# A change to a kernel

A Trainium2 kernel in raw Bass. Each change is traced through the code before it is run; then its result is given, and at the end why.

## The inputs

From the reference program:

~~~python
kernel_name = 'mk_prb_d4_jaxref_r8_1af2cd'
~~~

The reference program's inputs, by name, type and shape:

~~~text
L0_attn_x: float32 [8, 256, 128]
L0_attn_norm_w: float32 [128]
L0_attn_A_w: float32 [128, 128]
L0_attn_A_b: float32 [128]
L0_attn_B_w: float32 [128, 128]
L0_attn_C_w: float32 [128, 128]
L0_attn_D_w: float32 [128, 128]
L0_attn_out_w: float32 [128, 128]
L0_attn_out_b: float32 [128]
L0_ffn_gate_w: float32 [128, 8]
L0_ffn_Wg: float32 [8, 128, 352]
L0_ffn_Wu: float32 [8, 128, 352]
L0_ffn_Wd: float32 [8, 352, 128]
L0_ffn_Sg: float32 [128, 176]
L0_ffn_Su: float32 [128, 176]
L0_ffn_Sd: float32 [176, 128]
L1_attn_W_write: float32 [128, 128]
L1_attn_W_read: float32 [128, 128]
L1_attn_W_alpha: float32 [1, 128]
L1_attn_W_beta: float32 [1, 128]
L1_attn_A_log: float32 [1]
L1_attn_dt_bias: float32 [1]
L1_ffn_wqkv: float32 [2, 128, 1536]
L1_ffn_q_scale: float32 [2, 64]
L1_ffn_k_scale: float32 [2, 64]
L1_ffn_wo: float32 [2, 512, 128]
L1_ffn_ln_g: float32 [2, 128]
L1_ffn_ln_b: float32 [2, 128]
L1_ffn_w1: float32 [2, 128, 682]
L1_ffn_b1: float32 [2, 682]
L1_ffn_w2: float32 [2, 341, 128]
L1_ffn_b2: float32 [2, 128]
L2_attn_Wc_down: float32 [128, 64]
L2_attn_Wq_up: float32 [64, 128]
L2_attn_Wkv_up: float32 [64, 16]
L2_attn_Wc_proj: float32 [128, 128]
L2_ffn_Wqkv: float32 [6, 128, 3072]
L2_ffn_q_scale: float32 [6, 64]
L2_ffn_k_scale: float32 [6, 64]
L2_ffn_Wo: float32 [6, 1024, 128]
L2_ffn_ln_g: float32 [6, 128]
L2_ffn_ln_b: float32 [6, 128]
L2_ffn_W1: float32 [6, 128, 682]
L2_ffn_b1: float32 [6, 682]
L2_ffn_W2: float32 [6, 341, 128]
L2_ffn_b2: float32 [6, 128]
L3_attn_gamma: float32 [128]
L3_attn_beta: float32 [128]
L3_attn_Wq: float32 [128, 128]
L3_attn_Wk: float32 [128, 128]
L3_attn_Wv: float32 [128, 128]
L3_attn_Wr: float32 [128, 128]
L3_attn_u_bias: float32 [16, 8]
L3_attn_v_bias: float32 [16, 8]
L3_attn_Wo: float32 [128, 128]
L3_attn_bo: float32 [128]
L3_attn_rel_pos_emb: float32 [1251, 128]
L3_ffn_gate_w: float32 [128, 8]
L3_ffn_gate_up_w: float32 [8, 128, 512]
L3_ffn_down_w: float32 [8, 256, 128]
~~~

## The kernel

This version passes the check below. Parts that the changes do not touch are left out, as marked.

~~~python
from contextlib import ExitStack
import numpy as np
import concourse.bass as bass
from concourse import mybir
from concourse.alu_op_type import AluOpType as ALU
F32 = mybir.dt.float32
ACT = mybir.ActivationFunctionType
AX = mybir.AxisListType
P = 128
BATCH, LEN, DIM = 8, 256, 128
TOK = BATCH * LEN
BANK = 512
CH = TOK // BANK
TILES = TOK // P
# ... lines 15 to 19 left out
        self.psum = ctx.enter_context(nc.psum_tensor("psum", [P, 8, BANK], F32))
# ... lines 21 to 29 left out
        self.nc, self.core = core.nc, core
# ... lines 31 to 40 left out
    def sem(self, name):
        if name not in self.sems:
            self.sems[name] = self.ctx.enter_context(self.nc.semaphore(f"{self.tag}_{name}"))
        return self.sems[name]
# ... lines 45 to 55 left out
def cols(i, width, size=None):
    return bass.ds(i * width, size or width)
def over(ap, *dims):
    return bass.AP(ap.tensor, ap.offset, [list(ap.ap[0])] + [list(d) for d in dims])
def load(core, names):
    nc, psum = core.nc, core.psum
    with Stage(core) as st:
        sem = st.sem
        bufs = [(core.keep(n, list(core.dram[n].shape)), core.dram[n]) for n in names]
        rows = st.sb("rows", [P, TILES, P])
# ... lines 66 to 98 left out
def store_stream(core, src, out):
    nc, psum = core.nc, core.psum
    with Stage(core) as st:
        sem = st.sem
        rows = st.sb("rows", [P, TILES, P])
        with st.block() as block:
# ... lines 105 to 116 left out
            def _(sp):
                for c in range(CH):
                    sp.wait_ge(sem("copied"), c + 1)
                    dst = out.rearrange("(t p) d -> p t d", p=P)[:, 4 * c:4 * c + 4, :]
                    sp.dma_start(dst, rows[:, 4 * c:4 * c + 4, :]).then_inc(sem("stored"), 16)
                sp.wait_ge(sem("stored"), 16 * CH)
        st.clear()
def norm_programs(core, st, src, dst, eps, gain=None, bias=None, shift=False):
    nc, psum = core.nc, core.psum
    sem = st.sem
# ... lines 127 to 206 left out
def layernorm(core, src, dst, eps, gain=None, bias=None):
# ... lines 208 to 220 left out
def gated_scan(core):
    nc, psum = core.nc, core.psum
    with Stage(core) as st:
        sem = st.sem
# ... lines 225 to 232 left out
        with st.block() as block:
# ... lines 234 to 258 left out
            def _(pe):
# ... lines 260 to 270 left out
                def project_out(g):
                    pe.wait_ge(sem("gated"), g + 1)
                    pe.matmul(psum[:, g, :], w[:, 4, :], h[:, g % 2, :], start=True, stop=True).then_inc(sem("out"), 1)
# ... lines 274 to 284 left out
            def _(dve):
# ... lines 286 to 301 left out
                for g in range(CH):
# ... lines 303 to 309 left out
                    for b in range(BANK // LEN):
                        dve.tensor_tensor_scan(part[:, g, cols(b, LEN)], a[:, g % 2, cols(b, LEN)],
                                               db[:, g % 2, cols(b, LEN)], 0.0, ALU.mult, ALU.add).then_inc(sem("scanned"), 1)
# ... lines 313 to 321 left out
def experts(core, level, n_exp, hidden, softmax_first, shared):
    nc, psum, dram = core.nc, core.psum, core.dram
    nic = hidden // P
    wg_d, wu_d, wd_d = (dram[f"{level}_{n}"] for n in ("wg", "wu", "wd"))
    with Stage(core) as st:
        sem = st.sem
        gate_w = core.c[level + "_gate"]
        E = n_exp
        logits = st.sb("logits", [P, TILES, E])
        comb = st.sb("comb", [P, TILES, E])
        top = st.sb("top", [P, TILES])
# ... lines 333 to 337 left out
        mine = (lambda t: t[:, :, :].unsqueeze(3).to_broadcast([P, TILES, E, E]))
        with st.block() as block:
# ... lines 340 to 350 left out
            def _(dve):
# ... lines 352 to 359 left out
                dve.tensor_tensor(comb[:, :, :], logits[:, :, :],
                                  over(top[:, :], [1, TILES], [0, E]), ALU.subtract).then_inc(sem("less_top"), 1)
# ... lines 362 to 390 left out
            def _(sp):
                sp.wait_ge(sem("combT"), 1)
                sp.dma_start(core.comb_d, combT[:, :]).then_inc(sem("stored"), 16)
                sp.wait_ge(sem("stored"), 16)
        st.clear()
    with Stage(core) as st:
        sem = st.sem
# ... lines 398 to 404 left out
        def run(block, jobs, weigh, first):
# ... lines 406 to 408 left out
            def _(pe):
# ... lines 410 to 413 left out
                def up(k):
# ... lines 415 to 422 left out
                    if weigh:
                        pe.wait_ge(sem("weighed"), units.index((j, buf, c)) + 1)
# ... lines 425 to 521 left out
def delta_rule(core):
    nc, psum = core.nc, core.psum
    C = 64
    NC = BANK // C
    NT = BANK // P
    with Stage(core) as st:
        sem = st.sem
        wide = lambda n: st.sb(n, [P, NT, P])
        flat = lambda t: t[:, :, :].rearrange("p t n -> p (t n)")
        bank = lambda i: psum[:, i, :].rearrange("p (t n) -> p t n", t=NT)
# ... lines 532 to 534 left out
        LT, T, N, TD, ND, TO, NO, intraT = (wide(n) for n in ("LT", "T", "N", "TD", "ND", "TO", "NO", "intraT"))
# ... lines 536 to 538 left out
        S = st.sb("S", [P, 2, P])
# ... lines 540 to 551 left out
        with nc.Fori(0, CH) as g:
            with st.block() as block:
# ... lines 554 to 572 left out
                    act.activation(flat(N), psum[:, 6, :], ACT.Copy).then_inc(sem("N"), 1)
# ... lines 574 to 617 left out
                    pe.wait_ge(sem("N"), 1)
# ... lines 619 to 678 left out
                def _(dve):
# ... lines 680 to 683 left out
                    dve.tensor_scalar(flat(z), psum[:, 2, :], dt_bias, None, ALU.add).then_inc(sem("z"), 1)
# ... lines 685 to 698 left out
                    dve.scalar_tensor_tensor(flat(z), flat(z), 0.0, flat(soft), ALU.max, ALU.add).then_inc(sem("softplus"), 1)
# ... lines 700 to 702 left out
                    dve.tensor_tensor_scan(flat(cum), core.c["reset"][:, :], flat(z), 0.0, ALU.mult, ALU.add).then_inc(sem("cum"), 1)
# ... lines 704 to 713 left out
                    dve.tensor_tensor(flat(LT).rearrange("p (t n) -> p t n", t=NT), bank(3),
                                      over(core.c["chunk_mask"][:, :], [0, NT], [1, P]), ALU.add).then_inc(sem("masked"), 1)
# ... lines 716 to 730 left out
                    dve.tensor_tensor(X1[:, :, :], TD[:, :, :], ident4, ALU.add).then_inc(sem("X1"), 1)
                    dve.wait_ge(sem("N"), 1)
# ... lines 733 to 737 left out
                    def plus(buf, b, old, name, wait):
                        dve.wait_ge(sem(wait), 1)
                        dve.tensor_tensor(flat(buf), psum[:, b, :], flat(old), ALU.add).then_inc(sem(name), 1)
# ... lines 741 to 747 left out
                    dve.tensor_tensor(Z1[:, :, :], bank(5), ident4, ALU.add).then_inc(sem("Z1_kept"), 1)
# ... lines 749 to 753 left out
                    for c in range(4):
# ... lines 755 to 763 left out
                        for b in range(2):
# ... lines 765 to 770 left out
                            else:
                                dve.wait_ge(sem("state"), 2 * (c - 1) + b + 1)
                                dve.scalar_tensor_tensor(S[:, b, :], S[:, b, :], end, psum[:, 6 + b, 0:P],
                                                         ALU.mult, ALU.add).then_inc(sem("state"), 1)
# ... lines 775 to 777 left out
                    dve.tensor_tensor(flat(z), core.x[:, cols(g, BANK)], x_g, ALU.add).then_inc(sem("residual"), 1)
                    dve.wait_ge(sem("residual"), 1)
                    dve.wait_ge(sem("projected"), 1)
                    dve.tensor_tensor(core.x[:, cols(g, BANK)], psum[:, 0, :], flat(z), ALU.add).then_inc(sem("done"), 1)
            st.clear()
def mlp(core, w, prefetch):
    psum = core.psum
    with Stage(core) as st:
        sem = st.sem
# ... lines 787 to 792 left out
        with st.block() as block:
# ... lines 794 to 829 left out
                                   bias=w["cols"][:, nic + ic:nic + ic + 1]).then_inc(sem("gelu"), 1)
                    if ic == 0 and c + 1 < CH:
                        add_bias(act, c + 1)
            def residual(dve, c):
                dve.wait_ge(sem("down"), (c + 1) * nic)
                y = core.y[:, cols(c, BANK)]
                dve.scalar_tensor_tensor(y, psum[:, 4 + c, :], w["cols"][:, 2 * nic:2 * nic + 1], y,
                                         ALU.add, ALU.add).then_inc(sem("out"), 1)
            @block.vector
            def _(dve):
                norm_vector(dve)
                for k, (c, ic) in enumerate(steps):
# ... lines 842 to 845 left out
                    dve.scalar_tensor_tensor(hid[:, k % 2, :], psum[:, 2 + k % 2, :], w["cols"][:, ic:ic + 1],
                                             gel[:, k % 2, :], ALU.add, ALU.mult).then_inc(sem("hidden"), 1)
# ... lines 848 to 851 left out
def local_attention(core, st, heads, window, wqkv, wo, tab, mask):
    nc, psum = core.nc, core.psum
    DH, W, KW = 64, window, 2 * window
    G = heads // 8
# ... lines 856 to 860 left out
    sem = st.sem
    units = [(b, g, t) for b in range(BATCH) for g in range(G) for t in range(2)]
    N = len(units)
    PER = 2 * G
    Q, K, V, TURN, SCORES, OUT = 0, 1, 2, 3, 4, 6
# ... lines 866 to 891 left out
    TL, XL, OL = 3, 5, 6
    turns = []
    for s in range(N + OL):
        at = {"q": s - TL, "k": s - TL, "out": s - OL}
# ... lines 896 to 901 left out
    def tensor(pe):
# ... lines 903 to 936 left out
        def scores(u):
            b, g, t = units[u]
            pe.wait_ge(sem("kT"), u + 1)
            for j in range(4):
                for w in range(NW):
                    for e in range(2):
                        rows = slice(DH * e, DH * e + DH)
                        mm = pe.matmul(psum[W * w:W * w + W, SCORES + e, cols(j, KW)],
                                       qT[rows, u % 2, j, cols(w, W)],
                                       kT[rows, (u // 2) % 2, j, t * P + W * w:t * P + W * w + KW],
                                       start=False, stop=True, skip_group_check=True)
            mm.then_inc(sem("scores"), 1)
        def weigh(u):
# ... lines 950 to 955 left out
            for j in range(4):
                for w in range(NW):
                    for e in range(2):
                        src = va if w % 2 == 1 else vb
                        at = (2 * j + e) * (DH + 1)
                        rows, key = slice(0, P), (2 * j + e) * P
                        if narrow:
                            at = ((w // 2) * 4 + j) * (DH + 1)
                            rows, key = slice(DH * e, DH * e + DH), j * P
                        mm = pe.matmul(psum[W * w:W * w + W, OUT + e, cols(j, DH + 1)],
                                       prT[rows, u % 2, key + W * w:key + W * w + W],
                                       src[rows, r, at:at + DH + 1],
# ... lines 968 to 975 left out
        def project_out(j):
            g = units[2 * j][1]
            pe.wait_ge(sem("oT"), 2 * j + 2)
            for i in range(4):
# ... lines 980 to 986 stand in the diff
                if b == 0:
                    pe.wait_ge(sem("first_shifted"), 2)
                else:
                    pe.wait_ge(sem("shifted"), 2 * b)
# ... lines 991 to 996 stand in the diff
                if s >= 1:
                    pe.wait_ge(sem("k_rotated"), s)
                project(s, 1, K, "k")
            if old and not narrow:
# ... lines 1001 to 1003 left out
            if new:
                if s >= 1:
                    pe.wait_ge(sem("v"), s)
                if s - OL >= 2:
                    pe.wait_ge(sem("added"), (s - OL) // 2)
# ... lines 1009 to 1016 left out
                    turn_k(s - TL)
            if old:
                weigh(s - XL)
            if turned:
# ... lines 1021 to 1031 stand in the diff
        return 2 if t == 1 else 1
    def sync(sp_):
        for u, (b, g, t) in enumerate(units):
            r = u % RING
            done = sem(f"vb{r}")
            sp_.wait_ge(sem("v"), u + 1)
            if u == 0:
                sp_.wait_ge(sem("v_ones"), 1)
                sp_.wait_ge(sem("v_zeros"), 1)
            if narrow:
                hw = VW // 2
                before = va[:, :, :].rearrange("p r n -> p (r n)")
                for e in range(2):
                    lo, hi = slice(DH * e, DH * e + W), slice(DH * e + W, DH * e + DH)
                    if t == 1:
                        sp_.dma_start(vb[lo, r, :], before[hi, r * VW - hw:r * VW + hw]).then_inc(done, 16)
                    else:
                        sp_.dma_start(vb[lo, r, hw:], va[hi, r, 0:hw]).then_inc(done, 16)
                    sp_.dma_start(vb[hi, r, :], va[lo, r, :]).then_inc(done, 16)
            else:
                if t == 1:
                    sp_.dma_start(vb[0:half, r, :], va[half:, r - 1, :]).then_inc(done, 16)
                sp_.dma_start(vb[half:, r, :], va[0:half, r, :]).then_inc(done, 16)
    def scalar(act):
# ... lines 1056 to 1102 left out
        def shift(b):
            if b >= 2:
                act.wait_ge(sem("v_in"), (b - 1) * PER)
# ... lines 1106 to 1126 left out
    def gpsimd(pool):
        pool.memset(kT[:, :, :, 0:W], 0.0).then_inc(sem("k_pad"), 1)
        pool.memset(va[:, :, :].rearrange("p r (h d) -> p r h d", d=DH + 1)[:, :, :, DH:], 1.0).then_inc(sem("v_ones"), 1)
        def add(u, kind, name):
            pool.wait_ge(sem(("q_rotated", "k_rotated")[kind]), u + 1)
            pool.tensor_tensor(cs[:, kind, u % 3, :], cs[:, kind, u % 3, :], sn[:, kind, u % 2, :],
                               ALU.add).then_inc(sem(name), 1)
        def newton(j):
# ... lines 1135 to 1139 left out
            pool.tensor_scalar(y.bitcast(I32), square_sum.bitcast(I32), -0.5, float(MAGIC), ALU.mult,
                               ALU.add).then_inc(sem("step"), 1)
            for i in range(3):
# ... lines 1143 to 1148 left out
                pool.tensor_scalar(product, product, -0.5, 1.5, ALU.mult, ALU.add).then_inc(sem("step"), 1)
# ... lines 1150 to 1171 left out
    def vector(dve):
# ... lines 1173 to 1176 left out
        for w in range(NW):
            rows = slice(W * w, W * w + W)
            for t in range(2):
                dve.tensor_copy(band[rows, t, :], mask[rows, W * w:W * w + KW]).then_inc(sem("band"), 1)
# ... lines 1181 to 1183 left out
        for rows, width in zeros:
            last = dve.memset(vb[rows, :, 0:width].rearrange("p (r t) n -> p r t n", t=2)[:, :, 0, :], 0.0)
        last.then_inc(sem("v_zeros"), 1)
        def rotate(u, kind, part):
            bank = (Q, K)[kind]
# ... lines 1189 to 1204 left out
        def norms(u, kind):
            dve.tensor_reduce(ss[:, (u // 2) % 2, u % 2, 8 * kind:8 * kind + 8], sq[:, kind, :].rearrange("p (h d) -> p h d", h=8),
                              AX.X, ALU.add).then_inc(sem(("q_summed", "k_summed")[kind]), 1)
        def bank_scores():
            return psum[:, SCORES:SCORES + 2, 0:4 * KW].rearrange("p e (j k) -> p j e k", j=4)
        def top(u):
            dve.wait_ge(sem("scores"), u + 1)
            dve.tensor_reduce(mx[:, u % 2, :].rearrange("p (j e) -> p j e", e=2), bank_scores(),
                              AX.X, ALU.max).then_inc(sem("max"), 1)
# ... lines 1214 to 1231 left out
        def add(j):
            y = core.y[:, cols(units[2 * j][0], LEN)]
            dve.wait_ge(sem("out"), j + 1)
            if j >= 1:
# ... lines 1236 to 1243 stand in the diff
                top(s - TL - 1)
# ... lines 1245 to 1250 stand in the diff
                norms(s, 0)
                rotate(s, 1, 0)
                rotate(s, 1, 1)
                norms(s, 1)
# ... lines 1255 to 1260 left out
    st.clear()
def relative_attention(core):
    nc, psum = core.nc, core.psum
    H, DH, ROW = 16, 8, 32
# ... lines 1265 to 1282 stand in the diff
            side[last_of[b, t] + WL + 1] += [("back", b, t)]
# ... lines 1284 to 1297 stand in the diff
                return sem({"v": "v_kept", "out": "done"}[kind]), i + 1
            return sem(kind + "_kept"), 2 * i + j + 1
        qu = st.sb("qu", [P, 2, 4, LEN])
        kS = st.sb("kS", [P, 2, 4, LEN])
        vp = st.sb("vp", [P, 2, 2, H, ROW])
# ... lines 1303 to 1309 left out
        wq = st.sb("wq", [P, H, ROW])
        wk = st.sb("wk", [P, H, ROW])
        w = core.c["l3_w"]
        wr = st.sb("wr", [P, H, ROW])
        rS = st.sb("rS", [P, 4, BANK])
        qv = st.sb("qv", [P, 2, 4, LEN])
        bias = st.sb("bias", [P, 4, 2])
        raw = st.sb("raw", [P, RAW, 4, W3])
        rel = st.sb("rel", [P, REL, 2, BANK])
# ... lines 1319 to 1327 stand in the diff
                bank_free(("q", b, i))
                for j in range(2):
                    mm = pe.matmul(psum[:, side_bank(("q", b, i)), cols(j, LEN)], wide_weights(wq, 2 * i + j),
                                   src[:, cols(b, LEN)], start=True, stop=True)
                mm.then_inc(sem("q_in"), 1)
            def key(b, i):
                bank_free(("k", b, i))
                for j in range(2):
                    mm = pe.matmul(psum[:, side_bank(("k", b, i)), cols(j, LEN)], wide_weights(wk, 2 * i + j),
                                   src[:, cols(b, LEN)], start=True, stop=True)
                mm.then_inc(sem("k_in"), 1)
            def value(b):
                bank_free(("v", b, 0))
                for s in range(2):
                    mm = pe.matmul(psum[:, side_bank(("v", b, 0)), cols(s, P)],
                                   src[:, bass.ds(b * LEN + s * P, P)], w[:, 2, :], start=True, stop=True)
                mm.then_inc(sem("v_in"), 1)
            def relative(u, j):
                b, t, hq = units[u]
                bank_free(("r", u, j))
                if j == 0:
                    pe.wait_ge(sem("q_kept"), 2 * b + 2)
                row = ROW * RAW_ORDER[j]
                pe.matmul(psum[:, side_bank(("r", u, j)), 0:W3], qv[row:row + ROW, b % 2, hq, cols(t, P)],
                          rS[row:row + ROW, hq, P - P * t:P - P * t + W3], start=True,
                          stop=True).then_inc(sem("product"), 1)
            def scores_free(n, c):
# ... lines 1355 to 1360 stand in the diff
            def score(n, c, e):
                b, t, hq = units[n]
                row = ROW * (2 * c + e)
                return pe.matmul(psum[:, SCORES + 2 * c + e, 0:LEN], qu[row:row + ROW, b % 2, hq, cols(t, P)],
                                 kS[row:row + ROW, b % 2, hq, :], start=True, stop=True, skip_group_check=True)
            def products(n, u, c):
# ... lines 1367 to 1369 left out
                for e in range(2):
                    if s_on:
                        mm = score(n, c, e)
                    if r_on:
                        relative(u, 2 * c + e)
# ... lines 1375 to 1383 left out
            def weigh(n):
# ... lines 1385 to 1390 left out
                for s in range(2):
                    for r in range(4):
                        c, e = divmod(r, 2)
                        mm = pe.matmul(psum[ROW * r:ROW * r + ROW, WEIGHED, cols(hq, P)], vp[:, b % 2, s, 4 * hq + r, :],
# ... lines 1395 to 1407 left out
            def project_out(b):
                bank_free(("out", b, 0))
                pe.wait_ge(sem("oT"), 2 * b + 2)
                pe.matmul(psum[:, side_bank(("out", b, 0)), 0:LEN], w[:, 4, :], oT[:, b % 2, :], start=True,
                          stop=True).then_inc(sem("out"), 1)
            pe.wait_ge(sem("weights"), 1)
            for i in range(4):
                pe.matmul(psum[:, SCORES + i, :], wide_weights(wr, i), core.c["l3_remb"][:, :], start=True,
                          stop=True).then_inc(sem("r_in"), 1)
            for n in range(FIRST, N + 8):
                u = n + AHEAD
                if u == 0:
                    pe.wait_ge(sem("rS"), 4)
                products(n, u, 0)
                if 0 <= n - XL < N:
# ... lines 1423 to 1428 left out
                for kind, i, j in side[n]:
# ... lines 1430 to 1439 left out
                    elif kind == "out":
                        project_out(i)
        def sync(sp_):
            sp_.wait_ge(sem("bias_zero"), 1)
            spread = core.dram["l3_cols"].rearrange("(q r d) c -> r d q c", q=4, r=4)
            for r in range(4):
                sp_.dma_start(bias[ROW * r:ROW * r + DH, :, :], spread[r, :, :, 0:2]).then_inc(sem("bias"), 16)
            def row(u):
                b, t = units[u][:2]
# ... lines 1449 to 1462 stand in the diff
                sp_.dma_start(rel[:, u % REL, :, :].rearrange("p e (c n) -> p (e c) n", c=2),
                              skew[:, 4 * k * W3:4 * (k + 1) * W3].rearrange("p (h n) -> p h n", h=4)[:, :, 0:LEN]
                              ).then_inc(sem(f"rel{u % REL}"), 16)
            for u in range(N + 1):
                if u < N:
                    store(u)
                if u >= 1:
                    fetch(u - 1)
# ... lines 1471 to 1477 stand in the diff
            def exps(n, i):
                act.wait_ge(sem("probs_turned"), 2 * n + i + 1)
                if n >= 2:
                    act.wait_ge(sem("weighed"), n - 1)
                act.activation(prT[:, n % 2, 4 * i:4 * i + 4, :], psum[:, TURN, :].rearrange("p (j n) -> p j n", j=4),
                               ACT.Exp, scale=scale).then_inc(sem("probs"), 1)
            def relative(u, j):
                dst, at = keep_raw(act, u, j)
                act.activation(dst, at, ACT.Copy).then_inc(sem("raw_act"), 1)
            for n in range(FIRST, N + 8):
                u = n + AHEAD
                r_on = 0 <= u < N
                if r_on:
                    relative(u, 0)
                if 0 <= n - XL < N:
# ... lines 1493 to 1499 stand in the diff
                    for t in range(2):
                        if n == last_of[b, t] + WL:
                            act.wait_ge(sem("weighed"), last_of[b, t] + 1)
                            if b >= 1:
                                act.wait_ge(sem("back"), 2 * b + t - 1)
                            act.activation(oA[:, t, :], psum[:, WEIGHED, :], ACT.Copy).then_inc(sem("oA"), 1)
                for task in side[n]:
                    kind, b, j = task
                    at = psum[:, side_bank(task), :]
                    if kind == "k":
                        act.wait_ge(sem("k_in"), 2 * b + j + 1)
                        if b >= 2:
                            act.wait_ge(sem("scores"), 2 * PER * (b - 1))
                        act.activation(kS[:, b % 2, 2 * j:2 * j + 2, :], at.rearrange("p (h n) -> p h n", n=LEN),
                                       ACT.Copy).then_inc(sem("k_kept"), 1)
                    elif kind == "v":
# ... lines 1516 to 1518 left out
                        if b >= 2:
                            act.wait_ge(sem("weighed"), PER * (b - 1))
# ... lines 1521 to 1537 left out
        def vector(dve):
            dve.memset(bias[:, :, :], 0.0).then_inc(sem("bias_zero"), 1)
            for wide in (wq, wk, wr):
                last = dve.memset(wide[:, :, :], 0.0)
            last.then_inc(sem("w_zero"), 1)
            dve.wait_ge(sem("w_zero"), 1)
            for wide, i in ((wq, 0), (wk, 1), (wr, 3)):
                last = dve.tensor_copy(wide[:, :, 0:DH], w[:, i, :].rearrange("p (h d) -> p h d", d=DH))
            last.then_inc(sem("weights"), 1)
            for i in range(4):
                dve.wait_ge(sem("r_in"), i + 1)
                dve.tensor_copy(rS[:, i, :], psum[:, SCORES + i, :]).then_inc(sem("rS"), 1)
            def query(b, j):
                at = psum[:, side_bank(("q", b, j)), :].rearrange("p (h n) -> p h n", h=2)
                dve.wait_ge(sem("q_in"), 2 * b + j + 1)
                if b == 0:
                    dve.wait_ge(sem("bias"), 64)
                if b >= 2:
                    dve.wait_ge(sem("scores"), 2 * PER * (b - 1))
                dve.tensor_tensor(qv[:, b % 2, 2 * j:2 * j + 2, :], at,
                                  over(bias[:, 2 * j:, 1:], [2, 2], [0, LEN]), ALU.add)
                dve.tensor_tensor(qu[:, b % 2, 2 * j:2 * j + 2, :], at,
                                  over(bias[:, 2 * j:, 0:], [2, 2], [0, LEN]), ALU.add).then_inc(sem("q_kept"), 1)
            def add_relative(n, c):
                dve.wait_ge(sem("scores"), 2 * n + c + 1)
                if c == 0:
                    dve.wait_ge(sem(f"rel{n % REL}"), 16 * (n // REL + 1))
                    if n >= 3:
                        dve.wait_ge(sem("probs_turned"), 2 * (n - 2))
                dve.tensor_tensor(sp[:, n % 3, :, cols(c, LEN)], psum[:, SCORES + 2 * c:SCORES + 2 * c + 2, 0:LEN],
                                  rel[:, n % REL, :, cols(c, LEN)], ALU.add).then_inc(sem("added"), 1)
            def top(n):
                dve.wait_ge(sem("added"), 2 * n + 2)
                dve.tensor_reduce(mx[:, n % 3, 0:4], sp[:, n % 3, :, :].rearrange("p e (c k) -> p (e c) k", c=2),
                                  AX.X, ALU.max).then_inc(sem("max"), 1)
            def normal(b, t):
                back = psum[:, side_bank(("back", b, t)), :].rearrange("p (h c) -> p h c", c=ROW)
# ... lines 1575 to 1581 left out
            def residual(b):
                x = core.x[:, cols(b, LEN)]
                bo = core.c["l3_cols"][:, 2:3]
                dve.wait_ge(sem("out"), b + 1)
                dve.scalar_tensor_tensor(x, psum[:, side_bank(("out", b, 0)), 0:LEN], bo, x, ALU.add,
                                         ALU.add).then_inc(sem("done"), 1)
            for n in range(FIRST, N + 8):
                u = n + AHEAD
# ... lines 1590 to 1611 stand in the diff
        with st.block() as block:
            block.tensor(tensor)
            block.vector(vector)
            block.gpsimd(gpsimd)
            block.scalar(scalar)
            block.sync(sync)
        st.clear()
def wide_attention(core, causal):
    if not causal:
        return relative_attention(core)
    nc, psum = core.nc, core.psum
    H, DH, ROW = 16, 8, 32
    scale = 1.0 / float(np.sqrt(DH))
    src = core.xn if causal else core.h
    SCORES, SIDE, TURN, WEIGHED, BACK = 0, 2, 4, 6, 7
    AHEAD, RAW, REL, W3 = 6, 3, 8, 384
    BF16 = mybir.dt.bfloat16
    units = []
    for b in range(BATCH):
        for t in range(2):
            for rows in range(2):
                if causal and t == 0:
                    units.append((b, t, rows, (0, 1, 2, 3), P))
                else:
                    units += [(b, t, rows, (2 * i, 2 * i + 1), LEN) for i in range(2)]
    N, PER = len(units), len(units) // BATCH
    last_of = {(b, t): max(n for n, u in enumerate(units) if u[:2] == (b, t)) for b in range(BATCH) for t in range(2)}
    FIRST = -4 if causal else -AHEAD - 1
    XL, WL = 2, 3
    side = {n: [] for n in range(FIRST, N + 8)}
    if not causal:
        for u in range(N):
            side[u - AHEAD] += [("r", u, i) for i in range(4)]
# ... lines 1645 to 1656 left out
    order = [task for n in range(FIRST, N + 8) for task in side[n]]
    def side_bank(task):
        return SIDE + order.index(task) % 2
    with Stage(core) as st:
        sem = st.sem
        def freed(task):
            kind, i, j = task
            if kind == "r":
                return (sem("raw_act"), 3 * i + j + 1) if j < 3 else (sem("raw_dve"), i + 1)
            if kind == "q" or kind == "k" and not causal:
                return sem(kind + "_kept"), 2 * i + j + 1
            if kind == "turn":
                return sem("oT"), 2 * i + j + 1
            return sem({"lat": "lat", "k": "k_kept", "v": "v_kept", "out": "done"}[kind]), i + 1
# ... lines 1671 to 1688 left out
        else:
            w = core.c["l3_w"]
            wr = st.sb("wr", [P, H, ROW])
            rS = st.sb("rS", [P, 4, BANK])
            qv = st.sb("qv", [P, 2, 4, LEN])
            bias = st.sb("bias", [P, 4, 2])
            raw = st.sb("raw", [P, RAW, 4, W3])
# ... lines 1696 to 1698 left out
        def tensor(pe):
            ident = core.c["ident"]
            def bank_free(task):
                at = order.index(task)
                if at >= 2:
                    pe.wait_ge(*freed(order[at - 2]))
            def wide_weights(wide, i):
                return wide[:, 4 * i:4 * i + 4, :].rearrange("p h c -> p (h c)")
# ... lines 1707 to 1736 left out
            def relative(u, j):
                b, t, rows, hqs, keys = units[u]
                bank_free(("r", u, j))
                if j == 0:
                    pe.wait_ge(sem("q_kept"), 2 * b + 2)
                c, e = divmod(j, 2)
                r = slice(ROW * (2 * rows + e), ROW * (2 * rows + e) + ROW)
                pe.matmul(psum[:, side_bank(("r", u, j)), 0:W3], qv[r, b % 2, hqs[c], cols(t, P)],
                          rS[r, hqs[c], P - P * t:P - P * t + W3], start=True, stop=True).then_inc(sem("product"), 1)
            def open_scores(n):
                b, t, rows, hqs, keys = units[n]
                if n >= 1:
                    pe.wait_ge(sem("centred" if causal else "added"), n)
# ... lines 1750 to 1752 left out
                if causal:
                    for e in range(2):
                        bank = psum[:, SCORES + e, :].rearrange("p (h k) -> p h k", k=keys)[:, :, keys - P:]
                        pe.matmul(bank, ident16[:, :], over(band[:, :], [0, len(hqs)], [1, P]), start=True,
                                  stop=False, skip_group_check=True)
            def score(n, c, e):
                b, t, rows, hqs, keys = units[n]
# ... lines 1760 to 1770 left out
            def weigh(n):
                b, t, rows, hqs, keys = units[n]
# ... lines 1773 to 1798 left out
            def project_out(b):
                bank_free(("out", b, 0))
                pe.wait_ge(sem("oT"), 2 * b + 2)
                proj = core.c["l2_proj"][:, :] if causal else w[:, 4, :]
                pe.matmul(psum[:, side_bank(("out", b, 0)), 0:LEN], proj, oT[:, b % 2, :], start=True,
                          stop=True).then_inc(sem("out"), 1)
# ... lines 1805 to 1809 left out
            for n in range(FIRST, N + 8):
# ... lines 1811 to 1814 left out
                for c in range(len(heads_of(n)) if s_on else 2):
                    if s_on:
                        score(n, c, 0)
                    if r_on and c == 0:
                        if u == 0:
                            pe.wait_ge(sem("rS"), 4)
# ... lines 1821 to 1853 left out
        def sync(sp_):
            if causal:
                return
            sp_.wait_ge(sem("bias_zero"), 1)
            spread = core.dram["l3_cols"].rearrange("(q r d) c -> r d q c", q=4, r=4)
            for r in range(4):
                sp_.dma_start(bias[ROW * r:ROW * r + DH, :, :], spread[r, :, :, 0:2]).then_inc(sem("bias"), 16)
# ... lines 1861 to 1863 left out
            def store(u):
                row_u, k = row(u)
                sp_.wait_ge(sem("raw_act"), 3 * u + 3)
                sp_.wait_ge(sem("raw_dve"), u + 1)
                dst = row_u.rearrange("a (p n) -> (a p) n", p=P)
                sp_.dma_start(dst[:, 4 * k * W3:4 * (k + 1) * W3],
                              raw[:, u % RAW, :, :].rearrange("p h n -> p (h n)")).then_inc(sem(f"stored{u % RAW}"), 16)
            def fetch(u):
                row_u, k = row(u)
                sp_.wait_ge(sem(f"stored{u % RAW}"), 16 * (u // RAW + 1))
                if u >= REL:
                    sp_.wait_ge(sem("added"), u - REL + 1)
                skew = row_u[:, P - 1:P - 1 + P * (core.rel_pitch - 1)].rearrange("a (p n) -> (a p) n", p=P)
                sp_.dma_start(rel[:, u % REL, :, :].rearrange("p e (c n) -> p (e c) n", c=2),
                              skew[:, 4 * k * W3:4 * (k + 1) * W3].rearrange("p (h n) -> p h n", h=4)[:, :, 0:LEN]
                              ).then_inc(sem(f"rel{u % REL}"), 16)
# ... lines 1880 to 1884 left out
        def keep_raw(engine, u, j):
            engine.wait_ge(sem("product"), 4 * u + j + 1)
            if u >= RAW:
                engine.wait_ge(sem(f"stored{u % RAW}"), 16 * (u // RAW))
            c, e = divmod(j, 2)
            return raw[:, u % RAW, 2 * e + c, :], psum[:, side_bank(("r", u, j)), 0:W3]
        def scalar(act):
# ... lines 1892 to 1897 left out
            def relative(u, j):
                dst, at = keep_raw(act, u, j)
                act.activation(dst, at, ACT.Copy).then_inc(sem("raw_act"), 1)
            for n in range(FIRST, N + 8):
# ... lines 1902 to 1919 left out
                for task in side[n]:
# ... lines 1921 to 1927 left out
                    elif kind == "q" and causal:
                        act.wait_ge(sem("q_in"), 2 * b + j + 1)
                        if b >= 2:
                            act.wait_ge(sem("scores"), PER * (b - 1))
                        act.activation(qu[:, b % 2, 2 * j:2 * j + 2, :], at.rearrange("p (h n) -> p h n", h=2),
                                       ACT.Copy).then_inc(sem("q_kept"), 1)
                    elif kind == "k":
                        act.wait_ge(sem("k_in"), b + 1 if causal else 2 * b + j + 1)
                        if b >= 2:
                            act.wait_ge(sem("scores"), PER * (b - 1))
                        dst = kS[:, b % 2, 0:1, :] if causal else kS[:, b % 2, 2 * j:2 * j + 2, :]
                        act.activation(dst, at[:, 0:LEN * (1 if causal else 2)].rearrange("p (h n) -> p h n", n=LEN),
                                       ACT.Copy).then_inc(sem("k_kept"), 1)
                    elif kind == "v":
# ... lines 1942 to 1944 left out
                        if b >= 2:
                            act.wait_ge(sem("weighed"), PER * (b - 1))
# ... lines 1947 to 1965 left out
        def vector(dve):
# ... lines 1967 to 1977 left out
            else:
# ... lines 1979 to 1981 left out
                for i in range(4):
                    dve.wait_ge(sem("r_in"), i + 1)
                    dve.tensor_copy(rS[:, i, :], psum[:, 4 + i, :]).then_inc(sem("rS"), 1)
            def query(b, j):
# ... lines 1986 to 1989 left out
                if b >= 2:
                    dve.wait_ge(sem("scores"), PER * (b - 1))
                dve.tensor_tensor(qv[:, b % 2, 2 * j:2 * j + 2, :], at,
                                  over(bias[:, 2 * j:, 1:], [2, 2], [0, LEN]), ALU.add)
                dve.tensor_tensor(qu[:, b % 2, 2 * j:2 * j + 2, :], at,
                                  over(bias[:, 2 * j:, 0:], [2, 2], [0, LEN]), ALU.add).then_inc(sem("q_kept"), 1)
            def add_relative(n):
                dve.wait_ge(sem("scores"), n + 1)
                dve.wait_ge(sem(f"rel{n % REL}"), 16 * (n // REL + 1))
                if n >= 3:
                    dve.wait_ge(sem("probs_turned"), 2 * (n - 2))
                dve.tensor_tensor(sp[:, n % 3, :, :], psum[:, SCORES:SCORES + 2, :], rel[:, n % REL, :, :],
                                  ALU.add).then_inc(sem("added"), 1)
                dve.wait_ge(sem("added"), n + 1)
                dve.tensor_reduce(mx[:, n % 3, 0:4], sp[:, n % 3, :, :].rearrange("p e (c k) -> p (e c) k", c=2),
                                  AX.X, ALU.max).then_inc(sem("max"), 1)
            def centre(n):
                keys = units[n][4]
                nh = 2 * BANK // keys
                bank = psum[:, SCORES:SCORES + 2, :].rearrange("p e (c k) -> p (e c) k", k=keys)
                dve.wait_ge(sem("scores"), n + 1)
                dve.tensor_reduce(mx[:, n % 3, 0:nh], bank, AX.X, ALU.max).then_inc(sem("max"), 1)
# ... lines 2012 to 2025 left out
            def residual(b):
# ... lines 2027 to 2029 left out
                dve.scalar_tensor_tensor(x, psum[:, side_bank(("out", b, 0)), 0:LEN], bo, x, ALU.add,
                                         ALU.add).then_inc(sem("done"), 1)
            for n in range(FIRST, N + 8):
# ... lines 2033 to 2045 left out
                if not causal and 0 <= u < N:
                    dst, at = keep_raw(dve, u, 3)
                    dve.tensor_copy(dst, at).then_inc(sem("raw_dve"), 1)
# ... lines 2049 to 2144 left out
def local_stack(core, level, depth, heads, window):
    nc, dram = core.nc, core.dram
    inner = 3 * heads * 64
    with Stage(core) as st:
        sem = st.sem
# ... lines 2150 to 2153 left out
        wcols = st.sb("cols", [P, 9])
# ... lines 2155 to 2162 left out
        with st.block() as block:
# ... lines 2164 to 2168 left out
            def _(sp):
                load_attention(sp, sem("first"), bass.ds(0, 1))
# ... lines 2171 to 2193 left out
        with st.block() as block:
            @block.vector
            def _(dve):
                for c in range(CH):
                    dve.tensor_tensor(core.x[:, cols(c, BANK)], core.x[:, cols(c, BANK)],
                                      core.y[:, cols(c, BANK)], ALU.add).then_inc(sem("summed"), 1)
# ... lines 2200 to 2202 left out
        core = Core(nc, ctx, dram)
        core.comb_d = nc.dram_tensor("comb_d", (8, TOK), F32, kind="Internal").ap()
        core.rel_pitch = 17 * 384
        core.rel_d = nc.dram_tensor("rel_d", (TILES, P * core.rel_pitch), F32, kind="Internal").ap()
# ... lines 2207 to 2240 left out
~~~

## The check

Each version is built for the chip and then run in the instruction-level simulator with its race detector on. The run must end, and the outputs must be finite and agree with the reference within bounds. A version can fail by a data race, a semaphore race, a deadlock, NaN or inf, wrong values, a read of memory that it has not written, or a refusal by the build. The simulator fills memory that was never written with NaN and refuses most reads of bytes that still belong to an earlier tile.

## Change 1, to the kernel above

~~~diff
--- before.py
+++ after.py
@@ -980,7 +980,7 @@
                 mm = pe.matmul(psum[:, V, 0:LEN], wo[:, 4 * g + i, :], oT[:, j % 2, i, :],
                                start=(i == 0), stop=(i == 3))
             mm.then_inc(sem("out"), 1)
-        for s in range(N + OL):
+        for s in range(N + OL + 1):
             new, turned, old, done = s < N, 0 <= s - TL < N, 0 <= s - XL < N, 0 <= s - OL < N
             if new:
                 b = units[s][0]
@@ -991,6 +991,11 @@
                 if s >= 1:
                     pe.wait_ge(sem("q_rotated"), s)
                 project(s, 0, Q, "q")
+            if s > OL and (s - OL) % 2 == 0:
+                pe.wait_ge(sem("v"), min(s, N))
+                if s - OL >= 4:
+                    pe.wait_ge(sem("added"), (s - OL) // 2 - 1)
+                project_out((s - OL) // 2 - 1)
             if old:
                 turn_probs(s - XL, 0)
             if new:
@@ -1021,11 +1026,6 @@
                 scores(s - TL)
             if done:
                 turn_out(s - OL)
-                if (s - OL) % 2 == 1:
-                    pe.wait_ge(sem("v"), min(s + 1, N))
-                    if s - OL >= 2:
-                        pe.wait_ge(sem("added"), (s - OL) // 2)
-                    project_out((s - OL) // 2)
     def moves(t):
         if narrow:
             return 4
@@ -1236,8 +1236,6 @@
                 dve.wait_ge(sem("added"), j)
             dve.tensor_tensor(y, y, psum[:, V, 0:LEN], ALU.add).then_inc(sem("added"), 1)
         for s in range(N + OL + 1):
-            if s > OL and (s - OL - 1) % 2 == 1:
-                add((s - OL - 1) // 2)
             if 0 <= s - OL < N:
                 inverse(s - OL)
             if 0 <= s - TL - 1 < N:
@@ -1245,6 +1243,8 @@
                 centre(s - TL - 1)
             if 0 <= s - OL < N:
                 normal(s - OL)
+            if s > OL and (s - OL) % 2 == 0:
+                add((s - OL) // 2 - 1)
             if s < N:
                 rotate(s, 0, 0)
                 rotate(s, 0, 1)
@@ -1265,18 +1265,19 @@
     scale = 1.0 / float(np.sqrt(DH))
     src = core.h
     SCORES, SIDE, TURN, WEIGHED = 0, 4, 6, 7
-    AHEAD, RAW, REL, W3 = 6, 3, 8, 384
+    AHEAD, RAW, REL, W3 = 5, 3, 8, 384
     units = [(b, t, hq) for b in range(BATCH) for t in range(2) for hq in range(4)]
     N, PER = len(units), len(units) // BATCH
     last_of = {(b, t): PER * b + 4 * t + 3 for b in range(BATCH) for t in range(2)}
-    FIRST = -AHEAD - 1
+    FIRST = -AHEAD - 2
     XL, WL = 2, 3
     RAW_ORDER = (2, 3, 0, 1)
     side = {n: [] for n in range(FIRST, N + 8)}
     for u in range(N):
         side[u - AHEAD] += [("r", u, i) for i in range(4)]
     for b in range(BATCH):
-        side[b * PER - AHEAD - 1] += [("q", b, 0), ("q", b, 1)]
+        side[b * PER - AHEAD - 2] += [("q", b, 0)]
+        side[b * PER - AHEAD - 1] += [("q", b, 1)]
         side[b * PER - 3] += [("k", b, 0), ("k", b, 1)]
         side[b * PER - 2] += [("v", b, 0)]
         for t in range(2):
@@ -1284,14 +1285,25 @@
             side[last_of[b, t] + WL + 2] += [("turn", b, t)]
         side[last_of[b, 1] + WL + 3] += [("out", b, 0)]
     order = [task for n in range(FIRST, N + 8) for task in side[n]]
+    EARLY = sum(len(side[n]) for n in range(FIRST, 0))
+    banks = [i % 6 if i < EARLY else SIDE + i % 2 for i in range(len(order))]
+    bank_at = dict(zip(order, banks))
+    earlier = {task: next((order[k] for k in range(i - 1, -1, -1) if banks[k] == banks[i]), None)
+               for i, task in enumerate(order)}
+    last_early = [max(i for i in range(EARLY) if banks[i] == bank) for bank in range(SIDE)]
     def side_bank(task):
-        return SIDE + order.index(task) % 2
+        return bank_at[task]
+    def on_vector(u):
+        return (1, 3) if u < AHEAD else (1,)
+    def raw_count(u, j):
+        mine = j in on_vector(u)
+        return sum((i in on_vector(v)) == mine for v in range(u + 1) for i in range(4) if v < u or i <= j)
     with Stage(core) as st:
         sem = st.sem
         def freed(task):
             kind, i, j = task
             if kind == "r":
-                return (sem("raw_dve"), i + 1) if j == 1 else (sem("raw_act"), 3 * i + (1, 0, 2, 3)[j])
+                return sem("raw_dve" if j in on_vector(i) else "raw_act"), raw_count(i, j)
             if kind == "back" or kind == "turn":
                 return sem({"back": "o", "turn": "oT"}[kind]), 2 * i + j + 1
             if kind == "v" or kind == "out":
@@ -1319,9 +1331,8 @@
         def tensor(pe):
             ident = core.c["ident"]
             def bank_free(task):
-                at = order.index(task)
-                if at >= 2:
-                    pe.wait_ge(*freed(order[at - 2]))
+                if earlier[task] is not None:
+                    pe.wait_ge(*freed(earlier[task]))
             def wide_weights(wide, i):
                 return wide[:, 4 * i:4 * i + 4, :].rearrange("p h c -> p (h c)")
             def query(b, i):
@@ -1355,6 +1366,9 @@
                 b = units[n][0]
                 if n >= 1:
                     pe.wait_ge(sem("added"), 2 * (n - 1) + c + 1)
+                if n == 0 and c == 0:
+                    for i in last_early:
+                        pe.wait_ge(*freed(order[i]))
                 if n % PER == 0 and c == 0:
                     pe.wait_ge(sem("q_kept"), 2 * b + 2)
                     pe.wait_ge(sem("k_kept"), 2 * b + 2)
@@ -1449,14 +1463,16 @@
                 return core.rel_d[2 * b + t:2 * b + t + 1, :], u % 4
             def store(u):
                 row_u, k = row(u)
-                sp_.wait_ge(sem("raw_act"), 3 * u + 3)
-                sp_.wait_ge(sem("raw_dve"), u + 1)
-                dst = row_u.rearrange("a (p n) -> (a p) n", p=P)
-                sp_.dma_start(dst[:, 4 * k * W3:4 * (k + 1) * W3],
-                              raw[:, u % RAW, :, :].rearrange("p h n -> p (h n)")).then_inc(sem(f"stored{u % RAW}"), 16)
+                sp_.wait_ge(sem("raw_act"), raw_count(u, 2 if 3 in on_vector(u) else 3))
+                sp_.wait_ge(sem("raw_dve"), raw_count(u, on_vector(u)[-1]))
+                dst = row_u.rearrange("a (p h n) -> (a p) h n", p=P, n=W3)
+                for i in range(4):
+                    rows, span = cols(i, ROW), bass.ds(P - ROW - ROW * i, LEN + ROW)
+                    sp_.dma_start(dst[rows, 4 * k:4 * k + 4, span], raw[rows, u % RAW, :, span]
+                                  ).then_inc(sem(f"stored{u % RAW}"), 16)
             def fetch(u):
                 row_u, k = row(u)
-                sp_.wait_ge(sem(f"stored{u % RAW}"), 16 * (u // RAW + 1))
+                sp_.wait_ge(sem(f"stored{u % RAW}"), 64 * (u // RAW + 1))
                 if u >= REL:
                     sp_.wait_ge(sem("added"), 2 * (u - REL + 1))
                 skew = row_u[:, P - 1:P - 1 + P * (core.rel_pitch - 1)].rearrange("a (p n) -> (a p) n", p=P)
@@ -1471,7 +1487,7 @@
         def keep_raw(engine, u, j):
             engine.wait_ge(sem("product"), 4 * u + j + 1)
             if u >= RAW:
-                engine.wait_ge(sem(f"stored{u % RAW}"), 16 * (u // RAW))
+                engine.wait_ge(sem(f"stored{u % RAW}"), 64 * (u // RAW))
             c, e = divmod(RAW_ORDER[j], 2)
             return raw[:, u % RAW, 2 * e + c, :], psum[:, side_bank(("r", u, j)), 0:W3]
         def scalar(act):
@@ -1493,7 +1509,8 @@
                     exps(n - XL, 0)
                 if r_on:
                     relative(u, 2)
-                    relative(u, 3)
+                    if 3 not in on_vector(u):
+                        relative(u, 3)
                 if 0 <= n - XL < N:
                     exps(n - XL, 1)
                 for b in range(BATCH):
@@ -1590,22 +1607,21 @@
                 for kind, b, j in side[n - 1] if n > FIRST else []:
                     if kind == "out":
                         residual(b)
+                for i in on_vector(u) if 0 <= u < N else ():
+                    dst, at = keep_raw(dve, u, i)
+                    dve.tensor_copy(dst, at).then_inc(sem("raw_dve"), 1)
                 if 0 <= n < N:
                     add_relative(n, 0)
-                if 0 <= u < N:
-                    dst, at = keep_raw(dve, u, 1)
-                    dve.tensor_copy(dst, at).then_inc(sem("raw_dve"), 1)
-                if 0 <= n < N:
                     add_relative(n, 1)
                 for b in range(BATCH):
                     for t in range(2):
                         if n == last_of[b, t] + WL + 1:
                             normal(b, t)
-                if 0 <= n < N:
-                    top(n)
                 for kind, b, j in side[n]:
                     if kind == "q":
                         query(b, j)
+                if 0 <= n < N:
+                    top(n)
             for kind, b, j in side[N + 7]:
                 if kind == "out":
                     residual(b)
~~~

### Trace

**Step 1. The hunks in order.**
- Local attention, `tensor`: the loop gains a trip (`range(N + OL + 1)`). `project_out` moves from the end of odd `s - OL` to the middle of the next trip. It touches bank V (2) and semaphores `v`, `added`, `oT`, `out`.
- Local attention, `vector`: `add` moves from the head of the trip to after `normal`.
- Relative attention, tables: `AHEAD` 6 to 5, `FIRST` stays -7, the two first queries are split over two trips. `banks` spreads the early tasks over banks 0 to 5. New `bank_at`, `earlier`, `last_early`, `on_vector`, `raw_count`; `freed` uses the new counts.
- `bank_free` waits on the earlier task of the same bank, if there is one.
- `scores_free` waits for `last_early` at n = 0.
- `store` makes four DMAs of 32 partitions × 4 × 288; `fetch` and `keep_raw` count 64 per store.
- `scalar` leaves r 3 to the vector engine for u < 5.
- `vector`: raw copies come before both adds; `query` comes before `top`.

**Step 2. Does the moved `project_out` in local attention hang or hit bank 2?** OL is 6. At s = 8, PE waits `v` ≥ 8, so value 7 has left the bank. The `added` wait is skipped and `project_out(0)` runs, needing `oT` ≥ 2; the turns of units 0 and 1 were issued at s = 6 and 7. Later in the trip `if s - OL >= 2: pe.wait_ge(sem("added"), (s - OL) // 2)` asks for 1 before value 8 is written.

On the vector queue `add(0)` at s = 8 follows `inverse(2)`, `top(4)` and `normal(2)`. Scores 4 were issued at s = 7 (TL = 3) and `weigh(2)` at s = 7 (XL = 5). No printed wait there points forward. At s = 10 the new wait asks `added` ≥ 1, already met. At s = N + 6, `v` ≥ N and `project_out(N/2 - 1)` closes the count, since `add` also runs there. The scalar queue is left out; the printed waits show no cycle.

**Step 3. Do the shorter stores cover what `fetch` reads?** `skew` starts at 127 with pitch one less, so partition p, column n is raw column 127 - p + n, for n in 0..255. For block i, p runs from 32i to 32i + 31, so columns 96 - 32i to 382 - 32i are read. The store writes `bass.ds(P - ROW - ROW * i, LEN + ROW)`, that is 96 - 32i up to 383 - 32i. Block 3 covers 0..287 and reads 0..286; block 0 covers 96..383 and reads 96..382. All bytes are covered. `dst` has h = 17, and 4k + 4 is at most 16. Partitions stay in dim 0, as the SBUF page requires.

**Step 4. Are the counts right?** Four DMAs at 16 give 64 per store; `fetch` asks 64(u//3 + 1) and `keep_raw` asks 64(u//3). The next store on the same slot needs raw copies that waited for the previous 64, so increments of two stores do not mix.

For `raw_count`: u = 0 gives act 1 for j = 0, act 2 for j = 2, dve 1 for j = 1 and dve 2 for j = 3. At u = 5 act gives 11, 12, 13 and dve 11. The scalar queue issues 0, 2, then 3 when u ≥ 5, the same order. The last u is 63: act 10 + 3·59 = 187, dve 10 + 59 = 69. These agree.

**Step 5. Which banks do the early tasks take?** With AHEAD = 5:
- n = -7: q(0,0), index 0, bank 0.
- n = -6: q(0,1), index 1, bank 1.
- n = -5: r0, indices 2 to 5, banks 2, 3, 4, 5.
- n = -4: r1, banks 0, 1, 2, 3.
- n = -3: r2, banks 4, 5, 0, 1; then k banks 2, 3.
- n = -2: r3, banks 4, 5, 0, 1; then v bank 2.
- n = -1: r4, banks 3, 4, 5, 0.

EARLY is 25. Index 25, r(5,0), gets bank 5, whose earlier task is r(4,2) at index 23; `earlier` finds it.

At n = 0 `last_early` covers indices 24, 19, 20 and 21 for banks 0 to 3, so the first scores wait for all of them. That handover is closed.

**Step 6. Who uses banks 0 to 3 before the early tasks?** PE first runs `pe.matmul(psum[:, SCORES + i, :], wide_weights(wr, i), ...)` for i = 0..3, with SCORES = 0. The vector engine then waits `r_in` ≥ i + 1 and does `dve.tensor_copy(rS[:, i, :], psum[:, SCORES + i, :])`, incrementing `rS`. These uses are not tasks in `order`, so `earlier` does not know them.

What orders q(0,0) after the copy of bank 0? `earlier[("q", 0, 0)]` is None, so `bank_free` issues no wait. The body of `query` is printed: `bank_free`, then two matmuls into `side_bank`, bank 0. The loop's only wait on the copies is `if u == 0: pe.wait_ge(sem("rS"), 4)`, and u = n + 5, so it is reached at n = -5. Trips n = -7 (u = -2) and n = -6 (u = -1) come before it. In the earlier code the first queries stood in banks 4 and 5, so issuing them before that wait did not matter.

**Step 7. Could another wait close it?** Before these queries PE waits `weights`, which the vector engine increments before its rS copies. It says nothing of the copies. `products(-7, -2, 0)` has neither scores nor relatives to issue. The dispatch lines 1430 to 1439 are left out; no printed line puts an `rS` wait there. PE program order keeps q(0,0) behind the `r_in` matmuls but not behind a reader on another queue. So q(0,0) overwrites bank 0, and q(0,1) bank 1, while the vector reads of `rS` 0 and 1 are unordered with them. The PSUM page says a PE write and a VectorE access in one bank and quadrant must be guarded by a semaphore. Even when timing is kind, nothing orders the pair.

**Step 8. Remaining places.** r0 in banks 2 to 5 comes after `rS` ≥ 4. On the vector queue, raw copies at n = 0 need `product` 22, issued by PE with the scores of c = 0, so no cycle appears there. `query(1, 0)` at n = 1 before `top(1)` needs PE's side task of trip 1. That task waits on raw copies placed earlier in the same vector trip. `query(b, 0)` at n = 8b - 7 needs scores of units up to 8b - 9, already issued. These hold.

**Step 9. Weighing.** The stores, counts, late banks and local attention hold on the printed lines. The fault is the pair of first queries, moved into banks 0 and 1 ahead of the `rS` wait. It stands on every schedule as an unordered write after read, and a race detector should report it before any wrong value matters. The forecast is a data race on PSUM banks 0 and 1 between the first query matmuls and the `rS` copies.

Verdict before the run: it fails with a data race (chance of passing: 6 in 100).

### Result

The version failed with a data race.

~~~text
PsumBankConflict: PSUM bank conflict (core 0): DVE READ(psum) and the earlier PE WRITE(psum) both use PSUM bank 0, partitions 0-31, and nothing orders them: the earlier instruction is PE instruction #21378 and engine DVE is only synchronized with PE instructions through #21373.
Prior Instruction I-14530 :  PE Matmult out=[dt.float32@psum_set+256:[[4096, 128], [1, 256]]] in=[dt.float32@stream_h_set:[[2048, 128], [1, 256]], dt.float32@s18_wq_set+128:[[512, 128], [1, 128]]] start_tensor_calc=True stop_tensor_calc=True tile_size=(128, 128) tile_position=(0, 0)  update:S[s18_q_in]++1
Current Instruction I-17175 : DVE TensorCopy wait:S[s18_r_in]>=1 out=[dt.float32@s18_rS_set:[[2048, 128], [1, 512]]] in=[dt.float32@psum_set:[[4096, 128], [1, 512]]]  update:S[s18_rS]++1
~~~

## Trying a fix

Step 6 found this. The PE write at `psum_set+256`, reading `s18_wq_set+128`, is q(0,0)'s second matmul in bank 0; the DVE read waiting `s18_r_in` ≥ 1 is the first `rS` copy. The `rS` wait must precede both first queries; the PE loop's first trip supplies that.

~~~diff
--- before.py
+++ after.py
@@ -1431,5 +1431,5 @@
             for n in range(FIRST, N + 8):
                 u = n + AHEAD
-                if u == 0:
+                if n == FIRST:
                     pe.wait_ge(sem("rS"), 4)
                 products(n, u, 0)
~~~

At n = -7 PE now waits for all four copies before q(0,0) and q(0,1), and r0 at n = -5 stays covered. The copies need only `r_in`, whose matmuls PE issued before the loop, so no cycle arises and no count changes. The remaining risk is a second fault in the early banks, the stores or the moved vector work, resting on left-out lines; the printed waits there agree, so passing is likely. Chance of passing: 82 in 100.

The patched version passed the check.

The run confirms that waiting for `rS` on PE's first trip removes the race; it does not try looser waits, and the patched version was not run on a chip. The patch cures the fault. It gives up only overlap: q(0,0) needs `rS` ≥ 1 and q(0,1) ≥ 2, yet both now wait for 4. Waits of those sizes before the two queries, with the old one kept for r0, would mend it too.

## Why change 1 failed

The deciding rule is on the Trainium skill's PSUM page: accesses by two engines to one bank and quadrant need a semaphore. Before the change the setup was safe because the first queries sat in banks 4 and 5, away from the copies.

A chip could be harmed: for accesses that overlap the page gives `PSUM_COLLISION` with wrong reads, and a late copy would take query data as `rS`.

The trace in hindsight. Step 6 decided it. Step 7 closed off the other waits on the printed lines, naming lines 1430 to 1439 as unseen; the message confirms that nothing orders the pair there.

Step 8 names the wrong direct wait where it says of `q(1,0)` "That task waits on raw copies placed earlier in the same vector trip". Its index is 33, bank 5; the earlier task there is index 31, r(6,2), which the scalar engine frees through `raw_act` at 15. A vector copy still comes first: r(6,3), ahead of `q(1,0)` in `order`, takes bank 4 after r(6,1), which the vector engine frees, so the step's conclusion stands.

The bank table, 25 early tasks, raw counts and store spans recount correctly. Step 2 leaned on left-out scalar lines. The patched version keeps the stores, counts, early banks and moved `project_out`, and passed the check. No run tested those hunks one by one, and no second fault was named.

To carry over. When a bank rotation is widened to banks that setup code also uses, check that each task in one of those banks with no tracked predecessor is ordered after that bank's setup readers, and on which trip the wait for them is issued.
